# A change to a kernel

A Trainium2 kernel in raw Bass. Each change is traced through the code before it is run; then its result is given, and at the end why.

## The inputs

From the reference program:

~~~python
kernel_name = 'mk_gnn_ffn_d4_gnn_r32_2f7deb'
~~~

The reference program's inputs, by name, type and shape:

~~~text
x: float32 [625, 256]
src: int32 [10000]
dst: int32 [10000]
edge_type_2: int32 [10000]
L0_gnn_W_l: float32 [256, 256]
L0_gnn_W_r: float32 [256, 256]
L0_gnn_b_r: float32 [256]
L0_ffn_ln1_w: float32 [256]
L0_ffn_ln2_w: float32 [256]
L0_ffn_wq: float32 [256, 256]
L0_ffn_wk: float32 [128, 256]
L0_ffn_wv: float32 [128, 256]
L0_ffn_wo: float32 [256, 256]
L0_ffn_router_w: float32 [8, 256]
L0_ffn_w1: float32 [8, 682, 256]
L0_ffn_w2: float32 [8, 256, 682]
L0_ffn_w3: float32 [8, 682, 256]
L1_gnn_W_rel: float32 [2, 256, 256]
L1_gnn_b_rel: float32 [2, 256]
L1_gnn_W_ih: float32 [1024, 256]
L1_gnn_b_ih: float32 [1024]
L1_gnn_b_hh: float32 [1024]
L1_gnn_W1: float32 [128, 256]
L1_gnn_b1: float32 [128]
L1_gnn_W2: float32 [128, 128]
L1_gnn_b2: float32 [128]
L1_gnn_W3: float32 [256, 128]
L1_gnn_b3: float32 [256]
L1_ffn_gamma: float32 [256]
L1_ffn_beta: float32 [256]
L1_ffn_Wr: float32 [256, 8]
L1_ffn_br: float32 [8]
L1_ffn_W1: float32 [8, 256, 512]
L1_ffn_b1: float32 [8, 512]
L1_ffn_W2: float32 [8, 512, 256]
L1_ffn_b2: float32 [8, 256]
L2_gnn_W_u: float32 [8, 256]
L2_gnn_b_u: float32 [8]
L2_gnn_W_v: float32 [8, 256]
L2_ffn_router_w: float32 [8, 256]
L2_ffn_w1: float32 [8, 256, 256]
L2_ffn_b1: float32 [8, 256]
L2_ffn_w2: float32 [8, 256, 256]
L2_ffn_b2: float32 [8, 256]
L3_gnn_dWl1: float32 [3, 256, 256]
L3_gnn_dWr1: float32 [3, 256, 256]
L3_gnn_db1: float32 [3, 256]
L3_gnn_dWl2: float32 [3, 256, 256]
L3_gnn_dWr2: float32 [3, 256, 256]
L3_gnn_db2: float32 [3, 256]
L3_gnn_pool_w: float32 [3, 256]
L3_gnn_uWl1: float32 [2, 256, 256]
L3_gnn_uWr1: float32 [2, 256, 256]
L3_gnn_ub1: float32 [2, 256]
L3_gnn_uWl2: float32 [2, 256, 256]
L3_gnn_uWr2: float32 [2, 256, 256]
L3_gnn_ub2: float32 [2, 256]
L3_ffn_W1: float32 [256, 1024]
L3_ffn_b1: float32 [1024]
L3_ffn_Wg: float32 [1024, 8]
L3_ffn_bg: float32 [8]
L3_ffn_Wd: float32 [8, 1024, 256]
L3_ffn_bd: float32 [8, 256]
~~~

## The kernel

This version passes the check below. Parts that the changes do not touch are left out, as marked.

~~~python
from contextlib import ExitStack
import numpy as np
import concourse.bass as bass
from concourse import mybir
F32 = mybir.dt.float32
BF16 = mybir.dt.bfloat16
F16 = mybir.dt.float16
I32 = mybir.dt.int32
ALU = mybir.AluOpType
ACT = mybir.ActivationFunctionType
AX = mybir.AxisListType
N = 625
D = 256
E = 10000
TP = 125
NT = N // TP
KD = D // 128
# ... lines 18 to 24 left out
ET = E // TP
GE = 4
NG = ET // GE
HALVES = ((0, 375), (375, 250))
HALF_TILES = ((0, 3), (3, 5))
LEVELS = (625, 313, 157, 79)
SLOTS = 128
# ... lines 32 to 54 left out
def tiles(n):
    return [(t, t * TP, min(TP, n - t * TP)) for t in range(-(-n // TP))]
class Fields:
    def __init__(self, *fields):
        self.at, self.size = {}, 0
# ... lines 60 to 65 left out
CONST = Fields(("ident", 128), ("ones", 128), ("iota", 626), ("cos", NT * 64), ("sin", NT * 64),
               ("causal", TP), ("before", TP), ("before8", 64), ("groups", 2 * NG), ("cummean", 3 * 313))
ROWS = Fields(("l0_b_r", D), ("l1_b_rel", 2 * D), ("l1_b3", D))
ROWS3 = Fields(*[(f"l3_db{k}_{i}", D) for i in range(3) for k in (1, 2)],
              *[(f"l3_ub{k}_{i}", D) for i in range(2) for k in (1, 2)])
COLS = Fields(("ln1_w", KD), ("ln2_w", KD), ("b_rel", 2 * KD), ("b_ih", 6), ("b_hh", 6), ("g_b1", 1), ("g_b2", 1),
              ("gamma", KD), ("beta", KD), ("l3_b1", 8), ("b_u", 1), ("l1_br", 1), ("l3_bg", 1))
W0 = Fields(("wl", KD * D), ("wr", KD * D), ("wqkv", KD * 512), ("wo", KD * D), ("router", KD * NX))
W1 = Fields(("w_rel", 2 * KD * D), ("w_ih", KD * 768), ("w1", KD * 128), ("w2", 128), ("w3", D))
WR = Fields(("l1", KD * NX), ("l2", KD * NX), ("l3", 8 * NX), ("wu", KD * NX), ("wv", KD * NX))
WG = Fields(*[(f"d{m}{k}_{i}", KD * D) for i in range(3) for k in (1, 2) for m in "lr"],
            *[(f"u{m}{k}_{i}", KD * D) for i in range(2) for k in (1, 2) for m in "lr"])
SLOT0 = KD * (2 * FULL0 + TAIL0) + M0 * D
def build(nc, io, out):
    with ExitStack() as ctx:
        def sb(name, shape, dt=F32):
            return ctx.enter_context(nc.sbuf_tensor(name, shape, dt))
        def sem(name):
            return ctx.enter_context(nc.semaphore(name))
        const = sb("const", [128, CONST.size])
        rows = sb("rows", [128, ROWS.size])
        cols = sb("cols", [128, COLS.size])
        w0 = sb("w0", [128, max(W0.size, KD * 1024)])
        w1 = sb("w1", [128, W1.size])
        rows3 = w1[:, 0:ROWS3.size]
        wr = sb("wr", [128, WR.size])
        b2s = sb("b2s", [NX, 3 * D])
        poolw = sb("poolw", [128, 3 * D])
        X = sb("X", [TP, NT, D])
        XN = sb("XN", [TP, NT, D])
        XWE = sb("XWE", [TP, NT, D + 1])
        ROOT = sb("ROOT", [TP, NT, D])
        XT = sb("XT", [128, KD, N])
        ST = sb("ST", [128, KD, N])
        AT = sb("AT", [TP, NT, N])
        MB = sb("MB", [128, NT * N])
        arena = sb("arena", [128, max(2 * NT * N, WG.size)])
        ring = sb("ring", [128, 2, SLOT0])
        HT = sb("HT", [128, 8 * N])
        col = sb("col", [TP, 256])
        gate = sb("gate", [TP, 6, NT, NX])
        comb = sb("comb", [TP, NT, NX])
        combT = sb("combT", [NX, N])
        silu = sb("silu", [128, 2, 375])
# ... lines 110 to 116 stand in the diff
            sem(x) for x in ("power_set", "cell_in", "tanh_in", "tanh_in_read", "tanh_out"))
        A0T = arena[0:TP, 0:NT * N].rearrange("p (t n) -> p t n", t=NT)
        A1T = arena[0:TP, NT * N:2 * NT * N].rearrange("p (t n) -> p t n", t=NT)
        AR = (A0T, A1T)
        PS = ctx.enter_context(nc.psum_tensor("PS", [128, 8, 512], F32))
        PF = PS[:, :, :].rearrange("p b n -> p (b n)")
        ident = CONST(const, "ident")
# ... lines 124 to 131 stand in the diff
        dve_full, dve_free = sem("dve_full"), sem("dve_free")
# ... lines 133 to 145 stand in the diff
        hid_full, hid_free, y_full, y_used = ({L: sem(f"{x}{L}") for L in (2,)}
                                              for x in ("hid_full", "hid_free", "y_full", "y_used"))
        silu_ready = sem("silu_ready")
# ... lines 149 to 170 left out
        rows_in, x_biased, skip_biased = sem("rows_in"), sem("x_biased"), sem("skip_biased")
# ... lines 172 to 175 left out
        def view(tensor, at, parts, *shape):
            size = int(np.prod(shape))
            v = tensor[0:parts, at:at + size]
            if len(shape) == 2:
                v = v.rearrange("p (a b) -> p a b", a=shape[0])
            if len(shape) == 3:
                v = v.rearrange("p (a b c) -> p a b c", a=shape[0], b=shape[1])
# ... lines 183 to 195 stand in the diff
        qk = view(MB, 0, TP, NT, 384)
        vv = view(MB, NT * 384, TP, NT, 128)
        rope = view(ROOT[:, :, :].rearrange("p t n -> p (t n)"), 0, TP, 2, 384)
        ahead_mask = scratch[:, 0:N]
        msg = (XWE, ROOT)
        lstm = view(HT, 0, 128, 6, N)
        XH = view(HT, 0, TP, NT, NX * 33)
        larger = view(HT, NT * NX * 33, TP, 2, N)
# ... lines 204 to 213 left out
        shift = [view(col, 200 + 16 * j, TP, 2, NT) for j in range(2)]
# ... lines 215 to 217 left out
        XL = {1: view(MB, 0, TP, 3, D), 2: view(MB, 768, TP, 2, D), 3: view(MB, 1280, TP, 1, D)}
# ... lines 219 to 222 left out
        ADJ = {1: view(HT, 2 * NT * 313, TP, 3, 313), 2: view(HT, (2 * NT + 3) * 313, TP, 2, 157)}
# ... lines 224 to 306 left out
        def _(pe):
# ... lines 308 to 313 left out
            def dve_bank():
                if n["v"] >= 4:
                    pe.wait_ge(dve_free, n["v"] - 3)
                n["v"] += 1
                return 4 + (n["v"] - 1) % 4
            def emptied():
                pe.wait_ge(act_free, n["a"])
                pe.wait_ge(dve_free, n["v"])
# ... lines 322 to 324 left out
            def transposes(src, rows_=N, wait=True, busy=0):
                ts = tiles(rows_)
                for part in (ts[:4], ts[4:]):
# ... lines 328 to 332 left out
                    for t, c0, c in part:
                        if wait:
                            n["xn"] += 1
                            pe.wait_ge(xn_ready, n["xn"])
                        mm = [pe.transpose(PS[:, banks[k], c0 - part[0][1]:c0 - part[0][1] + c],
                                           src[0:c, t, k * 128:(k + 1) * 128], ident[0:c, 0:c]) for k in range(KD)]
                    mm[0].then_inc(dve_full, 1)
                    mm[1].then_inc(act_full, 1)
            def root_tile(bank, src_t, wr_, c0, c):
                for k in range(KD):
# ... lines 343 to 354 stand in the diff
                                       start=(s == 0), stop=(s == len(ts) - 1))
                    mm.then_inc(dve_full, 1)
            def sage(src_t, adj, wl, wr_, rows_):
                for t, c0, c in tiles(rows_):
                    root_tile(act_bank(), src_t, wl, c0, c).then_inc(act_full, 1)
                for t, c0, c in tiles(rows_):
                    root_tile(dve_bank(), src_t, wr_, c0, c).then_inc(dve_full, 1)
                sage_sums(adj, rows_)
            def logits(src_t, w, kk):
# ... lines 364 to 368 left out
                mm.then_inc(dve_full, 1)
# ... lines 370 to 381 left out
            def bias2(which):
                pe.wait_ge(comb_ready, which)
                for part in (range(4), range(4, 5)):
# ... lines 385 to 388 left out
                    mm.then_inc(act_full, 1)
                pe.wait_ge(act_free, n["a"])
                if which == 2:
                    pe.wait_ge(y_used[2], 5 + NX * NT)
                for t in range(NT):
                    bank = dve_bank()
                    pe.matmul(PS[0:TP, bank, 0:D], combT[:, t * TP:(t + 1) * TP], b2s[:, (which - 1) * D:which * D],
                              start=True, stop=True).then_inc(dve_full, 1)
            def y_out(L, i, b, hid, w2, blocks, h_tiles):
                for t in h_tiles:
                    if t % 2 == 0:
                        pe.wait_ge(y_used[L], i * 10 + (5 * b + min(t + 2, NT)))
                    for k in range(blocks):
                        mm = pe.matmul(PS[0:TP, 5 + t // 2, (t % 2) * D:(t % 2 + 1) * D],
                                       hid[:, k, t * TP:(t + 1) * TP], w2[:, k, :],
# ... lines 404 to 460 stand in the diff
                wqkv = wv(w0, W0, "wqkv", KD)
                for t, c0, c in tiles(N):
                    bank = dve_bank()
                    for k in range(KD):
                        mm = pe.matmul(PS[0:c, bank, :], XT[:, k, c0:c0 + c], wqkv[:, k, :],
                                       start=(k == 0), stop=(k == KD - 1))
                    mm.then_inc(dve_full, 1)
                for t, c0, c in tiles(N):
# ... lines 469 to 475 left out
                    mm.then_inc(dve_full, 1)
# ... lines 477 to 490 left out
                def turn(s):
# ... lines 492 to 496 left out
                    for kb in range(t + 1):
                        bank, at = (4 + j, kb * 128) if kb < 4 else (7, j * 128)
# ... lines 499 to 900 left out
            def layer3_moe():
# ... lines 902 to 949 left out
                    down(i)
                pe.wait_ge(ys_taken[3], BLOCKS[3])
# ... lines 952 to 958 stand in the diff
            layer1_moe()
            layer2_gnn()
# ... lines 961 to 964 left out
        def _(dve):
            n = {"v": 0, "chain": 0, "norm": 0}
            def link(ins):
                n["chain"] += 1
                ins.then_inc(chain, 1)
                dve.wait_ge(chain, n["chain"])
            def taken(ins):
                ins.then_inc(dve_free, 1)
            def bank():
                n["v"] += 1
                dve.wait_ge(dve_full, n["v"])
                return 4 + (n["v"] - 1) % 4
            def own_banks():
                dve.wait_ge(dve_free, n["v"])
            def rstd(power_base):
                n["norm"] += 1
                power_base.then_inc(var_ready, 1)
                dve.wait_ge(rstd_ready, n["norm"])
            def turned(pt):
                return PF[0:TP, pt * 512:pt * 512 + NT * 128].rearrange("p (k n) -> p k n", k=NT)[:, :, 0:TP]
            stats = col[:, 32:32 + NT * 6].rearrange("p (t s) -> p t s", t=NT)
# ... lines 986 to 994 left out
            def layer_norm(src, dst, signal, measured=False, times=1.0, plus=1e-5):
# ... lines 996 to 1031 left out
            def take_transposes(dst, rows_=N, scale=None, bias=None):
                ts = tiles(rows_)
                for part in (ts[:4], ts[4:]):
                    if not part:
                        continue
                    c0, c1 = part[0][1], part[-1][1] + part[-1][2]
                    b = bank()
                    if scale is None:
                        taken(dve.tensor_copy(dst[:, 0, c0:c1], PS[:, b, 0:c1 - c0]))
                    elif bias is None:
                        taken(dve.tensor_scalar(dst[:, 0, c0:c1], PS[:, b, 0:c1 - c0], scale[:, 0:1], None, ALU.mult))
                    else:
                        taken(dve.tensor_scalar(dst[:, 0, c0:c1], PS[:, b, 0:c1 - c0], scale[:, 0:1], bias[:, 0:1],
                                                ALU.mult, ALU.add))
            def take_projected(rows_):
                for t, c0, c in tiles(rows_):
                    b = bank()
                    taken(dve.tensor_copy(XWE[0:c, t, 0:D], PS[0:c, b, 0:D]))
# ... lines 1050 to 1055 left out
            def sage(rows_, level, first, finish):
                ts = tiles(rows_)
                rd = 80 + 8 * level
                for t, c0, c in ts:
                    b = bank()
                    if first:
                        link(dve.tensor_scalar(col[0:c, 120 + t:121 + t], PS[0:c, b, D:D + 1], 1.0, None, ALU.max))
                        link(dve.reciprocal(col[0:c, rd + t:rd + t + 1], col[0:c, 120 + t:121 + t]))
                    ins = dve.scalar_tensor_tensor(ROOT[0:c, t, :], PS[0:c, b, 0:D], col[0:c, rd + t:rd + t + 1],
                                                   ROOT[0:c, t, :], ALU.mult, ALU.add)
                    taken(ins)
                    own_banks()
                    finish(t, c)
# ... lines 1069 to 1074 left out
            def chained():
                dve.wait_ge(chain, n["chain"])
# ... lines 1077 to 1249 left out
            def experts(L):
                with dve.Fori(0, NX // 2) as i:
                    for b in range(2):
                        add_expert(L, i, b, range(NT))
# ... lines 1254 to 1341 stand in the diff
                layer_and_rms_norm()
                take_transposes(XT, scale=COLS(cols, "ln1_w"))
                cos = CONST(const, "cos", TP).rearrange("p (t n) -> p t n", t=NT)
                sin = CONST(const, "sin", TP).rearrange("p (t n) -> p t n", t=NT)
                for t in range(NT):
                    b = bank()
                    src = PS[0:TP, b, 0:384].rearrange("p (h n) -> p h n", h=6)
# ... lines 1349 to 1510 left out
                def shifts(h, t0, t1):
                    j = h % 2
                    link(dve.scalar_tensor_tensor(bent[j][:, t0:t1], umax[j][:, t0:t1], -0.2, v08[:, t0:t1, h],
                                                  ALU.mult, ALU.add))
                    link(dve.scalar_tensor_tensor(shift[j][:, 0, t0:t1], umax[j][:, t0:t1], -1.0, bent[j][:, t0:t1],
                                                  ALU.mult, ALU.min))
                    dve.tensor_tensor(shift[j][:, 1, t0:t1], shift[j][:, 0, t0:t1], v08[:, t0:t1, h],
                                      ALU.subtract).then_inc(shift_ready, 1)
# ... lines 1519 to 1640 left out
                        dve.tensor_scalar(PT[0:c, t, 0:kept], CONST(const, "iota", TP)[0:c, 0:kept], own, None,
                                          ALU.is_equal).then_inc(perm_ready, 1)
# ... lines 1643 to 1668 left out
            def layer3_moe():
# ... lines 1670 to 1686 left out
                for t in range(NT):
                    b = bank()
                    taken(dve.tensor_tensor(X[:, t, :], X[:, t, :], PS[0:TP, b, 0:D], ALU.add))
                own_banks()
                mix_rows(3)
            def own_norm():
# ... lines 1693 to 1699 stand in the diff
            layer1_moe()
            layer2_gnn()
# ... lines 1702 to 1705 left out
        def _(act):
# ... lines 1707 to 1709 left out
            def bank():
                n["a"] += 1
                act.wait_ge(act_full, n["a"])
                return (n["a"] - 1) % 4
            def take_transposes(dst, rows_=N, scale=None, bias=None):
                ts = tiles(rows_)
                for part in (ts[:4], ts[4:]):
                    if not part:
                        continue
                    c0, c1 = part[0][1], part[-1][1] + part[-1][2]
                    b = bank()
                    act.activation(dst[:, 1, c0:c1], PS[:, b, 0:c1 - c0], ACT.Identity,
                                   scale=1.0 if scale is None else scale[:, 1:2],
                                   bias=0.0 if bias is None else bias[:, 1:2]).then_inc(act_free, 1)
            def take_projected(rows_):
                for t, c0, c in tiles(rows_):
                    b = bank()
                    act.activation(XWE[0:c, t, 0:D], PS[0:c, b, 0:D], ACT.Copy).then_inc(act_free, 1)
            def feature_major(m_blocks, func, dst, bias):
                for m in range(m_blocks):
                    for c0, c in HALVES:
                        b = bank()
                        act.activation(dst(m)[:, c0:c0 + c], PS[:, b, 0:c], func, bias=bias(m)).then_inc(act_free, 1)
            def take_logits(name):
                for c0, c in HALVES:
                    b = bank()
                    act.activation(combT[:, c0:c0 + c], PS[0:NX, b, 0:c], ACT.Identity,
                                   bias=COLS(cols, name, NX)).then_inc(act_free, 1)
            def gating(L):
# ... lines 1739 to 1753 stand in the diff
                rsum = col[:, 164:166]
                rinv = col[:, 166:168]
                def weigh(s):
# ... lines 1757 to 1761 left out
                    act.activation(probs[:, j, 0:keys], PF[0:TP, j * 1024:j * 1024 + keys], ACT.Exp,
                                   bias=nmx[:, j:j + 1], scale=0.125, accum_out=rsum[:, j:j + 1]).then_inc(probs_ready, 1)
                def normalise(s):
# ... lines 1765 to 1767 left out
                    act.activation(probs[:, j, 0:keys], probs[:, j, 0:keys], ACT.Identity,
                                   scale=rinv[:, j:j + 1]).then_inc(scaled_ready, 1)
# ... lines 1770 to 1943 left out
            def layer3_moe():
# ... lines 1945 to 1957 left out
                for i in range(BLOCKS[3]):
# ... lines 1959 to 1961 left out
                    act.activation(xs[3][i % 2][:, 0:4, :], PS[:, 2 * (i % 2), :].rearrange("p (m n) -> p m n", m=4),
                                   ACT.Copy).then_inc(left_taken, 1)
                turn_comb()
            edges()
            act.wait_ge(small_in, 16 * 5)
# ... lines 1967 to 1975 left out
        def _(pool):
            pool.memset(power[:, :], -0.5).then_inc(power_set, 1)
            pool.wait_ge(power_set, 1)
            def rstd(j):
                pool.wait_ge(var_ready, j + 1)
                pool.tensor_tensor(col[:, 8:8 + NT], col[:, 0:NT], power[:, :], ALU.pow).then_inc(rstd_ready, 1)
            def bias_to_x(bias, normed):
# ... lines 1983 to 1990 stand in the diff
            pool.iota(number_i[:, 1:1 + MOST], [[SLOTS, MOST]], base=2 * N + 2 * NT,
# ... lines 1992 to 1997 stand in the diff
                               ALU.pow).then_inc(rstd_ready, 1)
            rstd(2)
# ... lines 2000 to 2028 left out
            pool.wait_ge(small_in, 16 * 5)
            pool.memset(wuv, 0.0).then_inc(wuv_ready, 1)
            pool.wait_ge(wuv_ready, 1)
            for at, name in ((0, "wu"), (32, "wv")):
                pool.tensor_copy(wuv[:, :, at:at + NX], wv(wr, WR, name, KD)).then_inc(wuv_ready, 1)
            for j in range(5, 9):
                rstd(j)
            pool.wait_ge(gnn3_in, 96)
            bias_to_x(ROWS3(rows3, "l3_ub2_0", TP), 8 * NT)
            for i in range(2):
                pool.wait_ge(perm_ready, pooled_tiles[i])
                for t, c0, c in tiles(LEVELS[i]):
                    pool.wait_ge(skip_ready, NT * i + t + 1)
                    pool.tensor_tensor(SKIP[i][0:c, t, :], SKIP[i][0:c, t, :],
                                       ROWS3(rows3, f"l3_ub1_{i}", TP)[0:c, :], ALU.add).then_inc(skip_biased, 1)
            rstd(9)
# ... lines 2045 to 2057 stand in the diff
            br = COLS.at["l1_br"][0]
            sp.dma_start(route[:, 304:304 + NX], io["cols"][0:NX, br:br + 1].rearrange("e o -> o e").broadcast_to([128, NX]),
                         allow_slow_non_contiguous=True).then_inc(router_in, 16)
            sp.dma_start(poolw[:, :], io["poolw"].broadcast_to([128, 3 * D])).then_inc(small_in, 16)
            def gnn3_part(j):
                part = WG.size // 5
                if j < 5:
                    sp.dma_start(arena[:, j * part:(j + 1) * part],
                                 io["gnn3"][:, j * part:(j + 1) * part]).then_inc(gnn3_in, 16)
                else:
                    sp.dma_start(rows3, io["rows3"].broadcast_to([128, ROWS3.size])).then_inc(gnn3_in, 16)
            def experts(L, size):
# ... lines 2070 to 2075 left out
                sp.wait_ge(act_free, hidden_turned["uv"])
# ... lines 2077 to 2186 left out
    put("iota", np.tile(np.arange(626), (128, 1)))
# ... lines 2188 to 2199 left out
    put("groups", np.tile(np.concatenate([NG - g, g + 1]), (128, 1)))
# ... lines 2201 to 2259 left out
    arrays, io = {}, {}
    for name, v in host.items():
        arrays[f"in_{name}"] = np.ascontiguousarray(v)
        io[name] = nc.dram_tensor(f"in_{name}", v.shape, mybir.dt.from_np(v.dtype), kind="ExternalInput").ap()
# ... lines 2264 to 2266 left out
~~~

## The check

Each version is built for the chip and then run in the instruction-level simulator with its race detector on. The run must end, and the outputs must be finite and agree with the reference within bounds. A version can fail by a data race, a semaphore race, a deadlock, NaN or inf, wrong values, a read of memory that it has not written, or a refusal by the build. The simulator fills memory that was never written with NaN and refuses most reads of bytes that still belong to an earlier tile.

## Change 1, to the kernel above

~~~diff
--- before.py
+++ after.py
@@ -110,7 +110,11 @@
         zeros = sb("zeros", [1, 512], BF16)
         bsum = sb("bsum", [128, 6])
         ranges = sb("ranges", [1, 3 * NT], I32)
-        inside_ready, ranges_ready = sem("inside_ready"), sem("ranges_ready")
+        inside_ready, counted, ranges_ready = sem("inside_ready"), sem("counted"), sem("ranges_ready")
+        patterns_out, patterns_ready, groups_in, tables_in = (
+            sem(x) for x in ("patterns_out", "patterns_ready", "groups_in", "tables_in"))
+        src_in, dst_in, means_ready, var_taken, root_added = (
+            sem(x) for x in ("src_in", "dst_in", "means_ready", "var_taken", "root_added"))
         power = sb("power", [TP, NT])
         scratch = sb("scratch", [TP, 2 * NT * NX * NX])
         power_set, cell_in, tanh_in, tanh_in_read, tanh_out = (
@@ -124,8 +128,8 @@
         ones = CONST(const, "ones")
         def wv(tensor, fields, name, k):
             return fields(tensor, name).rearrange("p (k n) -> p k n", k=k)
-        const_in, w0_in, x_in, edges_in, small_in, gnn3_in, w1_3_in = (
-            sem(n) for n in ("const_in", "w0_in", "x_in", "edges_in", "small_in", "gnn3_in", "w1_3_in"))
+        const_in, w0_in, x_in, type_in, small_in, gnn3_in, w1_3_in = (
+            sem(n) for n in ("const_in", "w0_in", "x_in", "type_in", "small_in", "gnn3_in", "w1_3_in"))
         slot_in = [sem(f"slot_in{b}") for b in range(2)]
         out_done = sem("out_done")
         act_full, act_free = sem("act_full"), sem("act_free")
@@ -133,13 +137,12 @@
         chain = sem("chain")
         onehots, edge_mm = sem("onehots"), sem("edge_mm")
         adj_full, adj_copied, adj_copied_act = sem("adj_full"), sem("adj_copied"), sem("adj_copied_act")
+        assert GE * NG == ET
         var_ready, rstd_ready = sem("var_ready"), sem("rstd_ready")
         xn_ready = sem("xn_ready")
         gnn_weights_used = sem("gnn_weights_used")
         layer_done = sem("layer_done")
         zeros_ready, at_ready, rope_ready = sem("zeros_ready"), sem("at_ready"), sem("rope_ready")
-        root_full = sem("root_full")
-        root_ready = sem("root_ready")
         scores_full, nmax_ready, probs_ready = sem("scores_full"), sem("nmax_ready"), sem("probs_ready")
         pt_full, pt_copied, y_out_full, y_taken = (sem(x) for x in ("pt_full", "pt_copied", "y_out_full", "y_taken"))
         logit_ready, exp_ready, comb_ready = sem("logit_ready"), sem("exp_ready"), sem("comb_ready")
@@ -183,13 +186,20 @@
             return v
         gate64 = view(scratch, 0, TP, 2, NT, NX * NX)
         nodes = view(MB, 0, TP, 3 * ET).bitcast(I32).rearrange("p (a e) -> p a e", a=3)
-        nodef = view(MB, 3 * ET, TP, 3, ET)
+        srcf = view(MB, 3 * ET, TP, ET)
+        keyf = view(MB, 4 * ET, TP, ET)
+        dstf = view(MB, 5 * ET, TP, ET)
         iota16 = view(MB, 6 * ET, TP, 313).bitcast(F16)
+        target16 = view(MB, 6 * ET + 313, TP, NT * TP).bitcast(F16).rearrange("p (d c) -> p d c", d=NT)
         src_hot = HT[0:TP, 0:GE * 313].bitcast(BF16).rearrange("p (q n) -> p q n", q=GE)
         dst_hot = HT[0:TP, GE * 313:GE * (313 + TP)].bitcast(BF16).rearrange("p (q n) -> p q n", q=GE)
-        inside = view(HT, 2000, TP, NT, ET)
-        local = view(HT, 2400, TP, NT, ET)
-        work = HT[0:1, 2800:2800 + 3 * NT * NG + 4 * NT]
+        inside = HT[0:TP, 1760:1760 + NT * ET // 2].bitcast(BF16).rearrange("p (d e) -> p d e", d=NT)
+        inside_flat = inside.rearrange("p d e -> p (d e)")
+        above = HT[0:TP, 1960:1960 + (NT + 1) * ET // 2].bitcast(BF16).rearrange("p (d e) -> p d e", d=NT + 1)
+        numbers = view(HT, 2200, TP, 626 + 2 * NT * TP).bitcast(I32)
+        sums = view(HT, 2200, TP, NT - 1, D + 1)
+        work = HT[0:1, 4100:4100 + 3 * NT * NG + 4 * NT]
+        AB = arena[0:TP, 0:2 * NT * N].rearrange("p (r t n) -> p r t n", r=2, t=NT)
         qkT = view(HT, 0, 128, 3, N)
         probs = view(HT, 3 * N, TP, 2, N)
         pT = [view(HT, 5 * N, TP, NT, 2 * TP), view(ST[:, :, :].rearrange("p k n -> p (k n)"), 0, TP, NT, 2 * TP)]
@@ -343,12 +353,10 @@
                     mm = pe.matmul(PS[0:c, bank, 0:D], src_t[:, k, c0:c0 + c], wr_[:, k, :],
                                    start=(k == 0), stop=(k == KD - 1))
                 return mm
-            def sage_sums(adj, rows_, adj_tiles=False):
+            def sage_sums(adj, rows_):
                 ts = tiles(rows_)
                 emptied()
                 for t, c0, c in ts:
-                    if adj_tiles:
-                        pe.wait_ge(at_ready, t + 1)
                     bank = dve_bank()
                     for s, s0, sc in ts:
                         mm = pe.matmul(PS[0:c, bank, 0:D + 1], adj[0:sc, s, c0:c0 + c], XWE[0:sc, s, :],
@@ -404,57 +412,82 @@
                                        start=(k == 0), stop=(k == blocks - 1))
                     mm.then_inc(y_full[L], 1)
             def edges():
-                pe.wait_ge(const_in, 16)
-                pe.wait_ge(inside_ready, NT)
-                for d in range(NT):
-                    mm = pe.matmul(PS[0:1, 7, d * ET:(d + 1) * ET], ones[0:TP, 0:1], inside[:, d, :],
-                                   start=True, stop=True)
-                mm.then_inc(dve_full, 4)
-                n["v"] = 4
-                transposes(XN)
-                pe.wait_ge(w0_in, 16)
-                emptied()
-                for t, c0, c in tiles(N):
-                    root_tile(dve_bank(), XT, wv(w0, W0, "wl", KD), c0, c).then_inc(dve_full, 1)
-                emptied()
-                pe.wait_ge(ranges_ready, 1)
-                for d in range(NT):
+                pe.wait_ge(inside_ready, 2)
+                mm = pe.matmul(PS[0:1, 7, 0:NT * ET], above[:, 0, 0:1], inside_flat, start=True, stop=True)
+                mm.then_inc(dve_full, 7)
+                n["v"] = 7
+                for _ in range(24):
+                    pe.matmul(PS[0:TP, 6, 0:2 * TP], inside_flat[:, 0:TP], inside_flat[:, 0:2 * TP], start=True, stop=True)
+                wl, wr_ = wv(w0, W0, "wl", KD), wv(w0, W0, "wr", KD)
+                def side_bank():
+                    if n["a"] >= 2:
+                        pe.wait_ge(act_free, n["a"] - 1)
+                    n["a"] += 1
+                    return 7 - (n["a"] - 1) % 2
+                def turn_nodes(ts):
+                    for k in range(KD):
+                        bank = side_bank()
+                        for t in ts:
+                            pe.wait_ge(xn_ready, t + 1)
+                            mm = pe.transpose(PS[:, bank, (t - ts[0]) * TP:(t - ts[0] + 1) * TP],
+                                              XN[:, t, k * 128:(k + 1) * 128], ident[0:TP, 0:TP])
+                        mm.then_inc(act_full, 1)
+                def sum_tile(t, bank):
+                    pe.wait_ge(at_ready, t + 1)
+                    pe.wait_ge(act_free, 9)
+                    for s in range(NT):
+                        mm = pe.matmul(PS[0:TP, bank, 0:D + 1], AT[:, s, t * TP:(t + 1) * TP], XWE[:, s, :],
+                                       start=(s == 0), stop=(s == NT - 1))
+                    return mm
+                def beside(d):
+                    if d == 0:
+                        pe.wait_ge(const_in, 16)
+                        turn_nodes(range(4))
+                        turn_nodes(range(4, 5))
+                        n["xn"] = NT
+                    if d == 1:
+                        pe.wait_ge(w0_in, 16)
+                        pe.wait_ge(act_free, n["a"])
+                        for t in range(NT):
+                            root_tile(side_bank(), XT, wl, t * TP, TP).then_inc(act_full, 1)
+                    if d == 2:
+                        for t in range(NT):
+                            root_tile(side_bank(), XT, wr_, t * TP, TP).then_inc(act_full, 1)
+                    for t in {2: (0, 1), 3: (2,), 4: (3,)}.get(d, ()):
+                        sum_tile(t, side_bank()).then_inc(act_full, 1)
+                    if d == 4:
+                        sum_tile(4, dve_bank()).then_inc(dve_full, 1)
+                def limits(d):
+                    if d == 1:
+                        pe.wait_ge(ranges_ready, 2)
                     start = pe.value_load(ranges[0:1, d:d + 1], min_val=0, max_val=NG - 1)
                     stop = pe.value_load(ranges[0:1, NT + d:NT + d + 1], min_val=1, max_val=NG)
-                    shift = pe.value_load(ranges[0:1, 2 * NT + d:2 * NT + d + 1], min_val=0, max_val=NT * NG)
-                    if d:
-                        pe.wait_ge(adj_copied, d)
-                        pe.wait_ge(adj_copied_act, d)
-                    else:
+                    return start, stop, pe.value_load(ranges[0:1, 2 * NT + d:2 * NT + d + 1], min_val=0, max_val=NT * NG)
+                pe.wait_ge(ranges_ready, 1)
+                start, stop, shift = limits(0)
+                for d in range(NT):
+                    base = 3 * (d % 2)
+                    if d >= 2:
+                        pe.wait_ge(adj_copied_act, d - 1)
+                    if d == 0:
                         pe.wait_ge(zeros_ready, 1)
-                    for m in range(NT):
-                        pe.matmul(PS[0:TP, m, 0:2 * TP], zeros[:, 0:TP], zeros[:, 0:2 * TP], start=True, stop=False)
+                    for b, c in ((0, 4 * TP), (1, 4 * TP), (2, 2 * TP)):
+                        pe.matmul(PS[0:TP, base + b, 0:c], zeros[:, 0:TP], zeros[:, 0:c], start=True, stop=False)
                     with pe.Fori(start, stop) as i:
                         for q in range(GE):
                             pe.wait_ge(onehots, shift * GE + i * GE + (q + 1))
                             for m in range(NT):
-                                mm = pe.matmul(PS[0:TP, m, 0:2 * TP], src_hot[:, q, m * TP:(m + 1) * TP],
-                                               dst_hot[:, q, :], start=False, stop=False)
+                                mm = pe.matmul(PS[0:TP, base + m // 2, m % 2 * 2 * TP:(m % 2 + 1) * 2 * TP],
+                                               src_hot[:, q, m * TP:(m + 1) * TP], dst_hot[:, q, :],
+                                               start=False, stop=False)
                             mm.then_inc(edge_mm, 1)
-                    for m in range(NT):
-                        mm = pe.matmul(PS[0:TP, m, 0:2 * TP], zeros[:, 0:TP], zeros[:, 0:2 * TP],
-                                       start=False, stop=True)
+                    for b, c in ((0, 4 * TP), (1, 4 * TP), (2, 2 * TP)):
+                        mm = pe.matmul(PS[0:TP, base + b, 0:c], zeros[:, 0:TP], zeros[:, 0:c], start=False, stop=True)
                     mm.then_inc(adj_full, 1)
-                    if d >= 3:
-                        pe.wait_ge(root_ready, d - 2)
-                    for k in range(KD):
-                        pe.matmul(PS[0:TP, 5 + d % 3, 0:D], XT[:, k, d * TP:(d + 1) * TP],
-                                  wv(w0, W0, "wr", KD)[:, k, :], start=(k == 0), stop=False)
-                    if d == 0:
-                        pe.wait_ge(rows_in, 16)
-                    pe.matmul(PS[0:TP, 5 + d % 3, 0:D], ones[0:1, 0:TP], ROWS(rows, "l0_b_r", 1),
-                              start=False, stop=True).then_inc(root_full, 1)
-                pe.wait_ge(root_ready, NT)
-                pe.wait_ge(adj_copied, NT)
-                pe.wait_ge(adj_copied_act, NT)
-            def layer0_gnn():
-                pe.wait_ge(small_in, 16 * 5)
-                sage_sums(AT, N, adj_tiles=True)
+                    if d + 1 < NT:
+                        start, stop, shift = limits(d + 1)
+                    beside(d)
+                pe.wait_ge(act_free, n["a"])
             def layer0_attention():
                 transposes(ROOT, busy=18)
                 emptied()
@@ -952,7 +985,7 @@
                 bias2(3)
             pe.sem_inc(edge_mm, GE * NG + GE)
             edges()
-            layer0_gnn()
+            pe.wait_ge(small_in, 16 * 5)
             layer0_attention()
             layer0_moe()
             layer1_gnn()
@@ -1254,88 +1287,109 @@
                 dve.wait_ge(y_used[L], 5 + NX * NT)
             def edges():
                 dve.sem_inc(onehots, GE * NG)
+                n["norm"] = 1
                 dve.memset(zeros[:, :], 0.0).then_inc(zeros_ready, 1)
-                dve.wait_ge(x_in, 16)
-                layer_norm(X, XN, True)
-                dve.wait_ge(const_in, 16)
-                dve.tensor_copy(iota16, CONST(const, "iota", TP))
+                dve.memset(above[:, 0, :], 1.0).then_inc(inside_ready, 1)
+                dve.memset(above[:, NT, :], 0.0)
                 dve.memset(XWE[:, :, D:D + 1], 1.0)
                 dve.memset(no_edge, -NEG)
-                dve.wait_ge(edges_in, 48)
-                link(dve.tensor_copy(nodef, nodes))
-                for d in range(NT):
-                    ins = dve.tensor_scalar(local[:, d, :], nodef[:, 1, :], -float(d * TP), None, ALU.add)
+                dve.wait_ge(patterns_out, 2)
+                dve.tensor_copy(iota16, numbers[:, 0:626]).then_inc(patterns_ready, 1)
+                dve.tensor_copy(target16.rearrange("p d c -> p (d c)"), numbers[:, 626:626 + 2 * NT * TP]
+                                ).then_inc(patterns_ready, 1)
+                dve.wait_ge(dst_in, 32)
+                link(dve.tensor_copy(dstf, nodes[:, 1, :]))
+                for d in range(1, NT):
+                    ins = dve.tensor_scalar(above[:, d, :], dstf, float(d * TP), None, ALU.is_ge)
                 link(ins)
-                for d in range(NT):
-                    ins = dve.tensor_scalar(scratch[:, d * ET:(d + 1) * ET], local[:, d, :], 0.0, None, ALU.is_ge)
-                link(ins)
-                for d in range(NT):
-                    dve.scalar_tensor_tensor(inside[:, d, :], local[:, d, :], float(TP),
-                                             scratch[:, d * ET:(d + 1) * ET], ALU.is_lt,
-                                             ALU.mult).then_inc(inside_ready, 1)
-                dve.wait_ge(inside_ready, NT)
-                for d in range(NT):
-                    ins = dve.scalar_tensor_tensor(local[:, d, :], nodef[:, 2, :], float(TP), local[:, d, :],
-                                                   ALU.mult, ALU.add)
-                link(ins)
-                for d in range(NT):
-                    ins = dve.scalar_tensor_tensor(local[:, d, :], local[:, d, :], 1.0, inside[:, d, :],
-                                                   ALU.add, ALU.mult)
-                link(ins)
-                link(dve.tensor_scalar(local, local, -1.0, None, ALU.add))
-                dve.wait_ge(dve_full, 4)
-                n["v"] = 4
+                dve.tensor_tensor(inside, above[:, 0:NT, :], above[:, 1:NT + 1, :], ALU.subtract).then_inc(inside_ready, 1)
+                dve.wait_ge(groups_in, 16)
+                dve.wait_ge(dve_full, 7)
+                n["v"] = 7
                 found = work[:, 0:NT * NG].rearrange("p (d g) -> p d g", d=NT)
-                first, last = (work[:, (1 + j) * NT * NG:(2 + j) * NT * NG].rearrange("p (d g) -> p d g", d=NT)
-                               for j in range(2))
+                ends = work[:, NT * NG:3 * NT * NG].rearrange("p (a d g) -> p a d g", a=2, d=NT)
                 lim = work[:, 3 * NT * NG:3 * NT * NG + 4 * NT].rearrange("p (a d) -> p a d", a=4)
                 dve.tensor_reduce(found, PS[0:1, 7, 0:NT * ET].rearrange("p (d g q) -> p d g q", d=NT, q=GE), AX.X,
-                                  ALU.add).then_inc(dve_free, 4)
-                dve.wait_ge(dve_free, 4)
-                take_transposes(XT)
-                link(dve.tensor_scalar(found, found, 0.0, None, ALU.is_gt))
+                                  ALU.add).then_inc(dve_free, 7)
+                dve.wait_ge(dve_free, 7)
                 weights = CONST(const, "groups", 1).rearrange("p (a g) -> p a g", a=2)
-                for j, v in enumerate((first, last)):
-                    link(dve.tensor_tensor(v, found, weights[:, j:j + 1, :].broadcast_to([1, NT, NG]), ALU.mult))
-                    link(dve.tensor_reduce(lim[:, j, :], v, AX.X, ALU.max))
-                link(dve.tensor_scalar(lim[:, 0, :], lim[:, 0, :], 1.0, None, ALU.max))
-                link(dve.tensor_scalar(lim[:, 0, :], lim[:, 0, :], -1.0, float(NG), ALU.mult, ALU.add))
-                link(dve.tensor_scalar(lim[:, 3, :], lim[:, 0, :], 1.0, None, ALU.add))
-                link(dve.tensor_tensor(lim[:, 1, :], lim[:, 1, :], lim[:, 3, :], ALU.max))
-                link(dve.tensor_tensor(lim[:, 3, :], lim[:, 1, :], lim[:, 0, :], ALU.subtract))
-                link(dve.memset(lim[:, 2, :], float(NG)))
-                for d in range(1, NT):
-                    link(dve.tensor_tensor(lim[:, 2, d:d + 1], lim[:, 2, d - 1:d], lim[:, 3, d - 1:d], ALU.add))
-                link(dve.tensor_tensor(lim[:, 2, :], lim[:, 2, :], lim[:, 0, :], ALU.subtract))
-                dve.tensor_copy(ranges[:, :], lim[:, 0:3, :].rearrange("p a d -> p (a d)")).then_inc(ranges_ready, 1)
-                take_projected(N)
+                for a in range(2):
+                    ins = dve.scalar_tensor_tensor(ends[:, a], found, 0.0, weights[:, a:a + 1, :].broadcast_to([1, NT, NG]),
+                                                   ALU.is_gt, ALU.mult)
+                link(ins)
+                link(dve.tensor_reduce(lim[:, 0:2, :], ends, AX.X, ALU.max))
+                link(dve.tensor_scalar(lim[:, 2, :], lim[:, 0, :], 1.0, None, ALU.max))
+                link(dve.tensor_scalar(lim[:, 0, :], lim[:, 2, :], -1.0, float(NG), ALU.mult, ALU.add))
+                link(dve.scalar_tensor_tensor(lim[:, 1, :], lim[:, 0, :], 1.0, lim[:, 1, :], ALU.add, ALU.max))
+                dve.tensor_copy(ranges[:, 0:2 * NT + 1], work[:, 3 * NT * NG:3 * NT * NG + 2 * NT + 1]).then_inc(ranges_ready, 1)
+                dve.wait_ge(src_in, 32)
+                dve.tensor_copy(srcf, nodes[:, 0, :]).then_inc(chain, 1)
+                dve.wait_ge(type_in, 32)
+                dve.tensor_copy(keyf, nodes[:, 2, :]).then_inc(chain, 1)
+                n["chain"] += 2
+                chained()
+                link(dve.scalar_tensor_tensor(keyf, keyf, float(N), dstf, ALU.mult, ALU.add))
+                dve.wait_ge(patterns_ready, 2)
                 dve.wait_ge(ranges_ready, 1)
-                for d in range(NT):
+                def limits(d):
+                    if d == 1:
+                        dve.wait_ge(ranges_ready, 2)
                     start = dve.value_load(ranges[0:1, d:d + 1], min_val=0, max_val=NG - 1)
                     stop = dve.value_load(ranges[0:1, NT + d:NT + d + 1], min_val=1, max_val=NG)
-                    shift = dve.value_load(ranges[0:1, 2 * NT + d:2 * NT + d + 1], min_val=0, max_val=NT * NG)
+                    return start, stop, dve.value_load(ranges[0:1, 2 * NT + d:2 * NT + d + 1], min_val=0, max_val=NT * NG)
+                def shifts():
+                    link(dve.tensor_tensor(lim[:, 3, :], lim[:, 1, :], lim[:, 0, :], ALU.subtract))
+                    link(dve.memset(lim[:, 2, :], float(NG)))
+                    for d in range(1, NT):
+                        link(dve.tensor_tensor(lim[:, 2, d:d + 1], lim[:, 2, d - 1:d], lim[:, 3, d - 1:d], ALU.add))
+                    link(dve.tensor_tensor(lim[:, 2, :], lim[:, 2, :], lim[:, 0, :], ALU.subtract))
+                    dve.tensor_copy(ranges[:, 2 * NT + 1:3 * NT], lim[:, 2, 1:NT]).then_inc(ranges_ready, 1)
+                def both_types(d):
+                    cut = slice(d * TP, (d + 1) * TP)
+                    dve.wait_ge(adj_copied_act, d + 1)
+                    dve.tensor_tensor(AT[:, :, cut], A0T[:, :, cut], A1T[:, :, cut], ALU.add).then_inc(at_ready, 1)
+                def finish(t, of):
+                    link(dve.tensor_scalar(col[0:TP, 120 + t:121 + t], of[:, D:D + 1], 1.0, None, ALU.max))
+                    link(dve.reciprocal(col[0:TP, 80 + t:81 + t], col[0:TP, 120 + t:121 + t]))
+                    dve.wait_ge(root_added, t + 2)
+                    ins = dve.scalar_tensor_tensor(X[:, t, :], of[:, 0:D], col[0:TP, 80 + t:81 + t], X[:, t, :],
+                                                   ALU.mult, ALU.add)
+                    link(ins)
+                    ins = dve.bn_stats(stats[:, t, :], X[:, t, :])
+                    return ins
+                def finish_taken(t):
+                    dve.wait_ge(act_free, 15 + t)
+                    return finish(t, sums[:, t, :])
+                start, stop, shift = limits(0)
+                for d in range(NT):
                     with dve.Fori(start, stop) as i:
                         for q in range(GE):
                             j = bass.ds(i * GE + q, 1)
                             dve.wait_ge(edge_mm, shift * GE + i * GE + (q + 1))
-                            dve.tensor_scalar(src_hot[:, q, :], iota16, nodef[:, 0, j], None, ALU.is_equal)
-                            dve.tensor_scalar(dst_hot[:, q, :], iota16[:, 0:2 * TP], local[:, d, j], None,
+                            dve.tensor_scalar(src_hot[:, q, :], iota16, srcf[:, j], None, ALU.is_equal)
+                            dve.tensor_scalar(dst_hot[:, q, :], target16[:, d, :], keyf[:, j], None,
                                               ALU.is_equal).then_inc(onehots, 1)
-                    dve.wait_ge(adj_full, d + 1)
-                    for r in range(2):
-                        ins = dve.tensor_copy(AR[r][:, 3:NT, d * TP:(d + 1) * TP], PS[0:TP, 3:NT, r * TP:(r + 1) * TP])
-                    ins.then_inc(adj_copied, 1)
-                dve.wait_ge(adj_copied, NT)
-                dve.wait_ge(adj_copied_act, NT)
-                for d in range(NT):
-                    cut = slice(d * TP, (d + 1) * TP)
-                    dve.tensor_tensor(AT[:, :, cut], A0T[:, :, cut], A1T[:, :, cut], ALU.add).then_inc(at_ready, 1)
-            def layer0_gnn():
-                dve.wait_ge(at_ready, NT)
-                dve.wait_ge(root_ready, NT)
-                sage(N, 0, True, add_to_x)
-                chained()
-                link(dve.bn_stats(stats[:, NT - 1, :], X[:, NT - 1, :]))
+                    if d == 0:
+                        shifts()
+                    if d + 1 < NT:
+                        start, stop, shift = limits(d + 1)
+                    if d:
+                        both_types(d - 1)
+                    for t in {3: (0,), 4: (1, 2)}.get(d, ()):
+                        finish_taken(t)
+                dve.wait_ge(adj_full, NT)
+                cut = slice((NT - 1) * TP, N)
+                dve.tensor_copy(AB[:, :, 2:4, cut], PS[0:TP, 1, 0:4 * TP].rearrange("p (m r c) -> p r m c", m=2, r=2))
+                dve.tensor_copy(AB[:, :, 4, cut], PS[0:TP, 2, 0:2 * TP].rearrange("p (r c) -> p r c", r=2)
+                                ).then_inc(adj_copied, 1)
+                dve.wait_ge(adj_copied, 1)
+                both_types(NT - 1)
+                finish_taken(NT - 2)
+                b = bank()
+                dve.wait_ge(act_free, 18)
+                ins = finish(NT - 1, PS[0:TP, b, 0:D + 1])
+                taken(ins)
+                own_banks()
             def layer0_attention():
                 dve.memset(ahead_mask[:, 0:N - TP], 0.0)
                 dve.tensor_copy(ahead_mask[:, N - TP:N], CONST(const, "causal", TP))
@@ -1693,7 +1747,7 @@
                 link(dve.tensor_copy(col[:, 16:17], col[:, 0:1]))
             edges()
             dve.wait_ge(small_in, 16 * 5)
-            layer0_gnn()
+            dve.wait_ge(tables_in, 32)
             layer0_attention()
             layer0_moe()
             layer1_gnn()
@@ -1739,15 +1793,54 @@
                 act.wait_ge(logit_ready, L + 1)
                 act.activation(gate[:, 1], gate[:, 1], ACT.Exp).then_inc(exp_ready, 1)
             def edges():
-                take_transposes(XT)
-                for d in range(NT):
+                total, neg_mean, squares, shift = (col[:, a:a + NT] for a in (24, 32, 40, 48))
+                act.wait_ge(x_in, 32)
+                for t in range(NT):
+                    ins = act.activation(XN[:, t, :], X[:, t, :], ACT.Copy, accum_out=total[:, t:t + 1])
+                ins.then_inc(means_ready, 1)
+                act.wait_ge(means_ready, 1)
+                act.activation(neg_mean, total, ACT.Copy, scale=-1.0 / D).then_inc(means_ready, 1)
+                act.wait_ge(means_ready, 2)
+                for t in range(NT):
+                    ins = act.activation(XN[:, t, :], X[:, t, :], ACT.Square, bias=neg_mean[:, t:t + 1],
+                                         accum_out=squares[:, t:t + 1])
+                ins.then_inc(var_ready, 1)
+                act.wait_ge(rstd_ready, 1)
+                for t in range(NT):
+                    act.activation(XN[:, t, :], X[:, t, :], ACT.Identity, scale=col[:, 8 + t:9 + t],
+                                   bias=shift[:, t:t + 1]).then_inc(xn_ready, 1)
+                def take(dst, src):
+                    b = n["a"]
+                    n["a"] += 1
+                    act.wait_ge(act_full, n["a"])
+                    act.activation(dst, PS[0:dst.shape[0], 7 - b % 2, 0:src], ACT.Copy).then_inc(act_free, 1)
+                def adjacency(d):
+                    cut = slice(d * TP, (d + 1) * TP)
+                    base = 3 * (d % 2)
                     act.wait_ge(adj_full, d + 1)
-                    for r in range(2):
-                        ins = act.activation(AR[r][:, 0:3, d * TP:(d + 1) * TP], PS[0:TP, 0:3, r * TP:(r + 1) * TP],
+                    for b in range(2 if d < NT - 1 else 1):
+                        ins = act.activation(AB[:, :, 2 * b:2 * b + 2, cut],
+                                             PS[0:TP, base + b, 0:4 * TP].rearrange("p (m r c) -> p r m c", m=2, r=2),
+                                             ACT.Copy)
+                    if d < NT - 1:
+                        ins = act.activation(AB[:, :, 4, cut], PS[0:TP, base + 2, 0:2 * TP].rearrange("p (r c) -> p r c", r=2),
                                              ACT.Copy)
                     ins.then_inc(adj_copied_act, 1)
-                    act.wait_ge(root_full, d + 1)
-                    act.activation(ROOT[:, d, :], PS[0:TP, 5 + d % 3, 0:D], ACT.Copy).then_inc(root_ready, 1)
+                for d in range(NT):
+                    adjacency(d)
+                    if d == 0:
+                        for k in range(KD):
+                            take(XT[:, k, 0:4 * TP], 4 * TP)
+                        for k in range(KD):
+                            take(XT[:, k, 4 * TP:N], TP)
+                    if d == 1:
+                        for t in range(NT):
+                            take(XWE[:, t, 0:D], D)
+                    if d == 2:
+                        for t in range(NT):
+                            take(ROOT[:, t, :], D)
+                    for t in {2: (0, 1), 3: (2,), 4: (3,)}.get(d, ()):
+                        take(sums[:, t, :], D + 1)
             def layer0_attention():
                 take_transposes(XT, scale=COLS(cols, "ln1_w"))
                 nmx = col[:, 162:164]
@@ -1983,8 +2076,18 @@
                 pool.wait_ge(xn_ready, normed)
                 pool.tensor_tensor(X[:, :, :], X[:, :, :], bias.unsqueeze(1).broadcast_to([TP, NT, D]),
                                    ALU.add).then_inc(x_biased, 1)
-            rstd(0)
+            pool.iota(numbers[:, 0:626], [[1, 626]], base=0, channel_multiplier=0).then_inc(patterns_out, 1)
+            pool.iota(numbers[:, 626:626 + 2 * NT * TP].rearrange("p (d r c) -> p d r c", d=NT, r=2),
+                      [[TP, NT], [N, 2], [1, TP]], base=0, channel_multiplier=0).then_inc(patterns_out, 1)
+            neg_mean, squares, shift = (col[:, a:a + NT] for a in (32, 40, 48))
+            pool.wait_ge(var_ready, 1)
+            pool.tensor_scalar(col[:, 0:NT], squares, 1.0 / D, 1e-5, ALU.mult, ALU.add).then_inc(var_taken, 1)
+            pool.wait_ge(var_taken, 1)
+            pool.tensor_tensor(col[:, 8:8 + NT], col[:, 0:NT], power[:, :], ALU.pow).then_inc(var_taken, 1)
+            pool.wait_ge(var_taken, 2)
+            pool.tensor_tensor(shift, neg_mean, col[:, 8:8 + NT], ALU.mult).then_inc(rstd_ready, 1)
             pool.wait_ge(const_in, 16)
+            pool.wait_ge(tables_in, 32)
             pool.tensor_tensor(upper, CONST(const, "before", TP), ident[0:TP, 0:TP], ALU.add).then_inc(pattern_ready, 1)
             pool.tensor_copy(ones16, ones[0:TP, 0:TP]).then_inc(pattern_ready, 1)
             pool.iota(number_i[:, 0:1], [[0, 1]], base=1, channel_multiplier=1).then_inc(numbered, 1)
@@ -1992,6 +2095,14 @@
                       channel_multiplier=1).then_inc(numbered, 1)
             pool.wait_ge(numbered, 2)
             pool.tensor_copy(number, number_i).then_inc(pattern_ready, 1)
+            pool.wait_ge(rows_in, 16)
+            pool.wait_ge(xn_ready, NT)
+            pool.tensor_tensor(X[:, :, :], X[:, :, :], ROWS(rows, "l0_b_r", TP).unsqueeze(1).broadcast_to([TP, NT, D]),
+                               ALU.add).then_inc(root_added, 1)
+            pool.wait_ge(root_added, 1)
+            for t in range(NT):
+                pool.wait_ge(act_free, 10 + t)
+                pool.tensor_tensor(X[:, t, :], X[:, t, :], ROOT[:, t, :], ALU.add).then_inc(root_added, 1)
             pool.wait_ge(var_ready, 2)
             two = col[:, 0:208].rearrange("p (a n) -> p a n", a=2)
             pool.tensor_tensor(two[:, :, 8:8 + NT], two[:, :, 0:NT], power[:, :].unsqueeze(1).broadcast_to([TP, 2, NT]),
@@ -2045,13 +2156,22 @@
             exchange(3)
         @block.sync
         def _(sp):
-            sp.dma_start(X[:, :, :], io["x"]).then_inc(x_in, 16)
-            sp.dma_start(nodes[:, 0, :], io["src"]).then_inc(edges_in, 16)
-            sp.dma_start(nodes[:, 1, :], io["dst"]).then_inc(edges_in, 16)
-            sp.dma_start(nodes[:, 2, :], io["etype"]).then_inc(edges_in, 16)
-            sp.dma_start(const[:, :], io["const"]).then_inc(const_in, 16)
+            def in_rows(dst, src, signal):
+                for p0, p1 in ((0, 120), (120, TP)):
+                    sp.dma_start(dst[p0:p1], src[p0:p1]).then_inc(signal, 16)
+            in_rows(nodes[:, 1, :], io["dst"], dst_in)
+            g0 = CONST.at["groups"][0]
+            g1 = g0 + 2 * NG
+            sp.dma_start(const[0:1, g0:g1], io["const"][0:1, g0:g1]).then_inc(groups_in, 16)
+            in_rows(X, io["x"], x_in)
+            in_rows(nodes[:, 0, :], io["src"], src_in)
+            in_rows(nodes[:, 2, :], io["etype"], type_in)
+            c0, c1 = CONST.at["iota"][0], CONST.at["cos"][0]
+            sp.dma_start(const[:, 0:c0], io["const"][:, 0:c0]).then_inc(const_in, 16)
             sp.dma_start(w0[:, 0:W0.size], io["w0"]).then_inc(w0_in, 16)
             sp.dma_start(rows[:, :], io["rows"].broadcast_to([128, ROWS.size])).then_inc(rows_in, 16)
+            for a, b in ((c1, g0), (g1, CONST.size)):
+                sp.dma_start(const[:, a:b], io["const"][:, a:b]).then_inc(tables_in, 16)
             for dst, name in ((cols[:, :], "cols"), (w1[:, :], "w1"),
                               (wr[:, :], "wr"), (b2s[:, :], "b2s")):
                 sp.dma_start(dst, io[name]).then_inc(small_in, 16)
~~~

### Trace

1. Hunks in order.
- Semaphores: adds `counted`, `patterns_out`, `patterns_ready`, `groups_in`, `tables_in`, `src_in`, `dst_in`, `means_ready`, `var_taken`, `root_added`; `edges_in` becomes `type_in`; `root_full` and `root_ready` go.
- Views: `srcf`, `keyf`, `dstf`, `target16` in MB; `inside`, `above`, `numbers`, `sums`, `work` in HT; `AB` over the arena.
- PE: `sage_sums` loses its `at_ready` wait. `edges` uses banks 0-2 and 3-5 in turn for adjacency and banks 7 and 6 for the rest. `layer0_gnn` goes.
- DVE: new `edges`, with F16 patterns and per-tile finish; a `tables_in` wait is added.
- ACT: does the first norm, the copies from banks 7/6 and most adjacency copies.
- Pool: iotas, the first rstd, and bias and root additions into X.
- SP: row-split loads, with `const` loaded in pieces.

2. Do the HT views overlap? `src_hot` is 0..1252, `dst_hot` 1252..1752, `inside` 1760..1960, `above` 1960..2200, `numbers` 2200..4076, `work` 4100..4420 and HT holds 5000. `sums` (2200..3228) lies on `numbers`. ACT first writes it after a matmul that waited `at_ready`, which DVE raises after both reads of `numbers`. In MB, `dstf` ends at 480, `iota16` at 793 and `target16` at 1418, so nothing collides.

3. Are the one-hot values exact? Key = type*625 + dst, at most 1249. The target is d*125 + r*625 + c, also at most 1249, and fp16 is exact to 2048. Column r*125+c of `dst_hot` feeds `AB[:, r, m, cut]`, in agreement with the `"p (m r c) -> p r m c"` copies.

4. Counting matmul. It needs `inside_ready` 2: the memset of `above[:, 0]` gives 1, the subtract 2. 400 columns fit bank 7. `dve_full` becomes 7, and DVE reduces and raises `dve_free` by 7. PE reuses bank 7 only after `ranges_ready` 1, which follows DVE's wait on `dve_free`. The next DVE bank is 4 + 7%4 = 7 on both sides.

5. Limits. `lim[2,0]` = NG - start, so shift*4 + start*4 = 80. PE first waits onehots 81 after DVE's `sem_inc` of 80. DVE waits edge_mm 81..84 against PE's initial 84. For d=1 both engines wait `ranges_ready` 2 before loading the remaining shifts, and the second write touches only ranges 11..14. The middle trips continue the same count.

6. Adjacency banks. d=0 uses 0-2, d=1 uses 3-5, d=2 uses 0-2 after `adj_copied_act` 1, and d=4 uses 0-2 after 3. Each opening zero matmul covers 500 or 250 columns, and its `start=True` clears a bank once before its m blocks accumulate. At d=4 ACT takes bank 0 and DVE banks 1 and 2, so they do not collide.

7. Side banks, PE against ACT. Indexes 0-3 are transposes (7,6,7,6), 4-8 wl, 9-13 wr, 14-15 sums 0 and 1, 16 sum 2 (bank 7), 17 sum 3 (bank 6). ACT takes 4, 5, 5, 2, 1, 1 with `7 - b % 2`, the same order. Can `sum_tile(4, dve_bank())` overwrite bank 7 before index 16 is copied? It waits `at_ready` 5, and DVE issues `both_types(4)` only after `finish_taken(2)` waited `act_free` 17. That closes it.

8. Is there a cycle at d=2? PE in `beside(2)` needs `at_ready` 2. DVE needs its d=2 loop, already fed by PE, plus `adj_copied_act` 2. ACT needs `adj_full` 2, raised earlier. Progress is possible. `finish_taken(0)` needs `act_free` 15 and `root_added` 2; Pool raises that after `act_free` 10, so it does not depend on DVE.

9. Norm. ACT gives total, -mean and squares; Pool gives rstd and shift with a wait between each. `stats` (col 32..61) covers `neg_mean`, `squares` and `shift`. DVE writes it only after `root_added`, which follows `xn_ready` NT, by when ACT has finished with `shift`. Pool's in-place X additions are chained the same way. `n["norm"] = 1` matches the `rstd_ready` count.

10. DMA counts: `x_in`, `src_in`, `dst_in`, `type_in` each reach 32 from two pieces and are waited at 32. `groups_in` is 16 for row 0 only, and its DVE reader is `CONST(const, "groups", 1)`, one partition.

11. Which columns of `const` arrive? Order: ident 0..128, ones 128..256, iota 256..882, cos from 882. So `c0` = 256 and `c1` = 882. The transfers are `const[:, 0:c0]`, row 0 of g0..g1, then `for a, b in ((c1, g0), (g1, CONST.size))`. Columns 256..881 are in none of them. The removed line `sp.dma_start(const[:, :], io["const"])` was the printed writer of those columns.

12. Does anything still read them? Inside DVE `edges` the old `CONST(const, "iota", TP)` copy is replaced by `numbers`. The unchanged pooling code still has `dve.tensor_scalar(PT[0:c, t, 0:kept], CONST(const, "iota", TP)[0:c, 0:kept], own, None, ALU.is_equal)`. This reads columns 256 onward on up to 125 partitions. Pool's iotas go to `numbers` in HT and to `number_i`, and `iota16` lies in MB. None lands in `const`. The added `tables_in` wait covers only cos onward and the part after groups. Left-out lines are common to both versions. A writer there would have been redundant beside the full load, and none is printed.

13. Consequence: before pooling, those bytes hold the simulator's NaN fill. An equality against NaN would not select any kept position, so the permutation would be useless even if the read were let through. The const readers `before`, `causal`, `cos` and `sin` are inside loaded ranges and behind `tables_in`.

14. Weighing. Counts, banks and ordering in the new edge phase close. The unloaded iota columns do not, and no schedule changes that. The first failure should be the read of never-written `const`. NaN or wrong values would be later forms of the same fault. The forecast is a fail by uninitialised read.

Verdict before the run: it reads memory that it has not written, or goes out of bounds (chance of passing: 6 in 100).

### Result

The version read memory that it had not written, or went out of bounds.

~~~text
RuntimeError: Attempt to read data for sbuf tensor const (id: 6) accessed memory that's uninitialized
~~~

## Trying a fix

Steps 11 and 12 found it. The message's tensor `const` has columns 256 to 881, field `iota`, in no transfer, and the `PT` comparison reads them. The first `tables_in` piece must start at `c0`, because DVE already waits for `tables_in` 32 before pooling.

~~~diff
--- before.py
+++ after.py
@@ -2167,9 +2167,9 @@
             in_rows(nodes[:, 0, :], io["src"], src_in)
             in_rows(nodes[:, 2, :], io["etype"], type_in)
-            c0, c1 = CONST.at["iota"][0], CONST.at["cos"][0]
+            c0 = CONST.at["iota"][0]
             sp.dma_start(const[:, 0:c0], io["const"][:, 0:c0]).then_inc(const_in, 16)
             sp.dma_start(w0[:, 0:W0.size], io["w0"]).then_inc(w0_in, 16)
             sp.dma_start(rows[:, :], io["rows"].broadcast_to([128, ROWS.size])).then_inc(rows_in, 16)
-            for a, b in ((c1, g0), (g1, CONST.size)):
+            for a, b in ((c0, g0), (g1, CONST.size)):
                 sp.dma_start(const[:, a:b], io["const"][:, a:b]).then_inc(tables_in, 16)
             for dst, name in ((cols[:, :], "cols"), (w1[:, :], "w1"),
~~~

The pieces 0 to `c0`, `c0` to `g0` and `g1` to the end now cover `const` on every partition, apart from the groups columns, whose printed reader uses row 0 alone. There are still two `tables_in` transfers, so the count stays 32, and no space is added. The edge phase reads none of the added columns. What remains is a fault in the new ordering that the first stop hid, or a left-out reader without that wait. Chance of passing: 88 in 100.

The patched version passed the check.

The run confirms that loading `c0` to `g0` clears the refused read, and the outputs agree with the reference; the patched version was not run on a chip. It cures the fault, keeps two `tables_in` transfers, and gives up no printed overlap. The run does not identify which instruction was refused. Rows 1 to 127 of `groups` still have no printed transfer, so a later reader of them would need one.

## Why change 1 failed

The rule, that a read needs bytes written earlier, comes from the check. Before the change one whole-tensor load wrote every field, and so protected the pooling line too. By the code a chip would be harmed as well: PT would be built by comparing leftover SBUF bytes instead of 0, 1, 2 and so on (not run).

The trace in hindsight. Steps 11 and 12 decided it: the column arithmetic, then the surviving reader. Step 8 is false in "so it does not depend on DVE". `act_free` 10 is the first `ROOT` copy, which ACT issues after `adjacency(2)`; that waits `adj_full` 3, whose matmuls need DVE's one-hots for d = 2. There is still no cycle there, since `finish_taken(0)` comes after DVE's d = 3 loop. The absence of another writer of `iota` in step 12 rested on left-out lines; the failure and the pass of the patched version support it. The first result settles that a read of unwritten bytes of `const` is refused, so the useless permutation of step 13 does not arise first.

To carry over. When one whole-tensor load is split into pieces, add up their columns and their rows against the fields and look for surviving readers of every omitted field, even where the changed phase no longer uses it.
